# A change to a kernel

A Trainium2 kernel in raw Bass. Each change is traced through the code before it is run; then its result is given, and at the end why.

## The inputs

From the reference program:

~~~python
kernel_name = 'mk_macaron_d1_jaxref_r8_033e99'
~~~

The reference program's inputs, by name, type and shape:

~~~text
L0_attn_x: float32 [4, 1024, 128]
L0_attn_norm1_w: float32 [128]
L0_attn_in_proj_w: float32 [548, 128]
L0_attn_conv_w: float32 [288, 4]
L0_attn_conv_b: float32 [288]
L0_attn_A_log: float32 [4, 16]
L0_attn_dt_bias: float32 [4]
L0_attn_D: float32 [4]
L0_attn_out_proj_w: float32 [128, 256]
L0_attn_norm2_w: float32 [128]
L0_attn_gate_w: float32 [352, 128]
L0_attn_up_w: float32 [352, 128]
L0_attn_down_w: float32 [128, 352]
L0_ffn_sw1: float32 [128, 256]
L0_ffn_sw2: float32 [128, 256]
L0_ffn_sw3: float32 [256, 128]
L0_ffn_ew1: float32 [8, 128, 256]
L0_ffn_ew2: float32 [8, 128, 256]
L0_ffn_ew3: float32 [8, 256, 128]
L0_ffn_rw: float32 [128, 8]
L0_ffn_rb: float32 [8]
~~~

## The kernel

This version passes the check below. Parts that the changes do not touch are left out, as marked.

~~~python
import numpy as np
import concourse.bass as bass
from concourse import mybir
from contextlib import ExitStack
F32 = mybir.dt.float32
F32R = mybir.dt.float32r
U32 = mybir.dt.uint32
I16 = mybir.dt.int16
BF16 = mybir.dt.bfloat16
ALU = mybir.AluOpType
ACT = mybir.ActivationFunctionType
P = 128
TOK = 4096
BT = 512
NB = TOK // BT
TT = BT // P
HID = 256
NE = 8
NT = 2 * TOK // P + NE
NPAIR = NT // 2
STRIDE = TOK + P
DUMMY = NE * STRIDE
ROW = P + 2
XIN = 8
YRING = 4
GROUP = 16
EARLY = 5
# ... lines 28 to 52 left out
        self.eng, self.sem, self.per, self.turn, self.k = eng, sem, per, turn, 0
# ... lines 54 to 68 left out
def macaron(nc, A, out):
    ctx = ExitStack()
    with ctx:
# ... lines 72 to 80 left out
        ident = sb("ident", [P, P])
# ... lines 82 to 94 left out
        x_tiles = part(0, [P, XIN, ROW])
        xt_more = arena[:, used[0] - XIN * ROW:used[0] - XIN * ROW + 2 * BT].rearrange("p (a b) -> p a b", a=2)
        y_out = part(0, [P, YRING, 2, P])
        hid_t = part(0, [P, 2, BT])
# ... lines 99 to 121 left out
                arena[:, 0:NB * TT * 2 * P].rearrange("p (r t c) -> p r t c", r=NB, t=TT))
        xt = sb("xt", [P, 2, BT])
        xt_at = (xt[:, 0, :], xt[:, 1, :], xt_more[:, 0, :], xt_more[:, 1, :])
        xt_hi = sb("xt_hi", [P, 2, 2 * P], F32R)
        xt_lo = sb("xt_lo", [P, 2, 2 * P], F32R)
        silu_a = sb("silu_a", [P, 2, BT])
        hid = sb("hid", [P, 2, 2, BT])
        xr = sb("xr", [P, BT])
        logits = sb("logits", [P, TT, NE])
        top = sb("top", [P, TT, 8])
        top_i = sb("top_i", [P, TT, 8], U32)
        top_f = sb("top_f", [P, TT, 2])
        gap = sb("gap", [P, TOK // P])
        gap_tanh = sb("gap_tanh", [P, TOK // P])
        share = sb("share", [P, 2, TOK // P])
        hot = sb("hot", [P, 2, 2, TT * NE])
        chosen = sb("chosen", [P, 2, TT * NE], BF16)
        base = sb("base", [P, NB + 1, NE])
        place = sb("place", [P, TT * NE])
        placed = sb("placed", [P, 2 * TT, NE])
        pos_f = sb("pos_f", [P, 2 * TT])
        pos = sb("pos", [P, NB, 2 * TT], U32)
        pad_row = sb("pad_row", [P, NE], U32)
        small = sb("small", [P, 4, NE])
        tile_e = sb("tile_e", [P, NT])
        tile_w = sb("tile_w", [P, NT], U32)
        row_f = sb("row_f", [P, NT])
        row_at = sb("row_at", [P, NT], U32)
        dest = sb("dest", [P, NT], U32)
        ps_a = ps("ps_a", [P, 2, BT])
        ps_b = ps("ps_b", [P, 2, BT])
        ps_go = ps("ps_go", [P, 2, BT])
        ps_tr = ps("ps_tr", [P, 2, BT])
# ... lines 155 to 160 stand in the diff
        pow_in = sb("pow_in", [P, 3])
        w_tap = sb("w_tap", [P, TAPS, DI])
        w_bc = sb("w_bc", [P, 2 * DS])
        w_z = sb("w_z", [P, DI])
        w_dt = sb("w_dt", [P, P])[:, :]
        w_out = sb("w_out", [P, 2, P])
        w_gate = sb("w_gate", [P, FF])
        w_up = sb("w_up", [P, FF])
        w_down = sb("w_down", [P, FC, P])
        restart = sb("restart", [P, CB, CH], BF16)
        restart_small = sb("restart_small", [P, TT, CT])
        causal = sb("causal", [P, CT, NH, CH], BF16)
        own_head = sb("own_head", [P, DI])
        halo_zero = sb("halo_zero", [P, TAPS - 1])
        zt = part(1, [P, TAPS - 1 + BT])
        zn = part(1, [P, TT, P])
        us = sb("us", [P, 2, 2, BT])[:, :, :, :]
        zs = sb("zs", [P, 2, 2, BT])[:, :, :, :]
        t_all = part(1, [P, 6, BT])
        t_more = hid.rearrange("p a b c -> p (a b) c")
        t0, t1, t2, t3 = ((t_all[:, n, :], t_more[:, n, :]) for n in range(4))
        t4 = (t_all[:, 4, :], silu_a[:, 0, :])
        t5 = t_all[:, 5, :]
        t6 = (xt[:, 0, :], xt[:, 1, :])
        t7 = sb("t7", [P, BT])[:, :]
        hn = silu_a[:, 1, :].rearrange("p (t d) -> p t d", t=TT)
        taps_in = us.rearrange("p a b c -> p (a b c)")[:, 0:TAPS * (DI + 2 * DS)].rearrange("p (k c) -> p k c", k=TAPS)
        columns_in = zs.rearrange("p a b c -> p (a b c)")[:, 0:IN_COLS]
        cfs = part(1, [P, 2, BT])
        bf = sb("bf", [P, TT, CT * P])[:, :, :]
        cfx = sb("cfx", [P, TT, CT * NH * CH])[:, :, :]
        decay = sb("decay", [P, 2, TT, CT * CT + CT + 2])
# ... lines 193 to 226 left out
        banks = [pair[:, k, :] for pair in (ps_a, ps_b, ps_go, ps_tr) for k in range(2)]
# ... lines 228 to 244 left out
        scattered = sem("scattered")
        tile_in = [sem(f"tile_in{i}") for i in range(XIN)]
        y_stored = [sem(f"y_stored{i}") for i in range(YRING)]
# ... lines 248 to 261 left out
        logits_read = sem("logits_read")
# ... lines 263 to 268 left out
        rank_read = sem("rank_read")
# ... lines 270 to 280 left out
        hi_ready = sem("hi_ready")
        lo_ready = sem("lo_ready")
# ... lines 283 to 289 left out
        answer_ready = sem("answer_ready")
# ... lines 291 to 317 left out
        def after(eng, semaphore, value):
            if not (isinstance(value, int) and value <= 0):
                eng.wait_ge(semaphore, value)
# ... lines 321 to 323 left out
        def early(block):
            return block if block and SQ * block[0] + block[1] < EARLY else None
# ... lines 326 to 336 left out
        def _(sp):
# ... lines 338 to 369 left out
            for call in range(2):
# ... lines 371 to 377 left out
                sp.wait_ge(scattered, 16 * 2 * TOK // P * (call + 1))
                sp.wait_ge(b_ps_ready, 2 * NB * (call + 1))
                for i in range(NT):
                    if i and i % GROUP == 0:
                        at += list(table(mybir.EngineType.SP, row_at, i, min(GROUP, NT - i), DUMMY))
                    if i >= XIN:
                        sp.wait_ge(t_ps_ready, call * NPAIR + (i - XIN) // 2 + 1)
                        sp.wait_ge(dest_ready, call * NPAIR + (i - XIN) // 2 + 1)
                    sp.dma_start(x_tiles[:, i % XIN, :], xs[bass.ds(at[i], P), :]).then_inc(tile_in[i % XIN], 16)
                for r in range(YRING):
                    sp.wait_ge(y_stored[r], 32 * (NPAIR // YRING) * (call + 1))
# ... lines 389 to 551 left out
                do(dt_sum, at(-2))
                do(bc_spread, at(-3))
                do(route_scatter, early(at(-9)), 3)
                do(gated_output, at(-4), 0)
            in_order(body)
        def pool_route_const(pool):
            pool.iota(iota[:, :], pattern=[[0, TT], [1, NE]], base=0, channel_multiplier=0,
                      allow_small_or_imprecise_dtypes=True).then_inc(route_const, 1)
            pool.iota(rows[:, :, P + 1], pattern=[[2 * P, TOK // P]], base=0, channel_multiplier=2,
                      allow_small_or_imprecise_dtypes=True).then_inc(route_const, 1)
            pool.iota(region[:, :], pattern=[[STRIDE, NE]], base=0, channel_multiplier=0,
                      allow_small_or_imprecise_dtypes=True).then_inc(route_const, 1)
            pool.iota(base[:, 0, :], pattern=[[STRIDE, NE]], base=0, channel_multiplier=0,
                      allow_small_or_imprecise_dtypes=True).then_inc(route_const, 1)
            pool.iota(tile_iota[:, :], pattern=[[1, NT]], base=0, channel_multiplier=0,
                      allow_small_or_imprecise_dtypes=True).then_inc(route_const, 1)
            pool.iota(tile_row[:, :], pattern=[[P, NT]], base=0, channel_multiplier=0,
                      allow_small_or_imprecise_dtypes=True).then_inc(route_const, 1)
            pool.memset(fill[:, 0:P], 0.0).then_inc(route_const, 1)
            pool.memset(fill[:, P:P + 1], -1.0).then_inc(route_const, 1)
            pool.memset(fill[:, P + 1:P + 2], float(4 * TOK)).then_inc(route_const, 1)
            pool.memset(ones[:, :], 1.0).then_inc(rank_const, 1)
            pool.memset(earlier[:, :], 1.0).then_inc(rank_const, 1)
            pool.wait_ge(rank_const, 2)
            pool.affine_select(out=earlier[:, :], in_=earlier[:, :], compare_op=ALU.is_gt, fill=0.0, base=0,
                               pattern=[[1, P]], channel_multiplier=-1).then_inc(rank_const, 1)
        def pool_rstd(pool, own, turn, blocks=1):
            at = slice(turn % NB, turn % NB + blocks)
            pool.wait_ge(mv_ready, turn + blocks)
            own.step(pool.tensor_scalar(var_eps[:, at, :], mv[:, at, :, 1], LN_EPS, None, ALU.add))
            own.settle()
            pool.tensor_tensor(rstd[:, at, :], var_eps[:, at, :], minus_half[:, 0:blocks, :], ALU.pow).then_inc(rstd_ready, blocks)
        def pool_scatter(pool, turn, which=range(2 * TT)):
# ... lines 585 to 590 stand in the diff
            pool.wait_ge(combined, NB)
            pool.iota(rows[:, :, P + 1], pattern=[[2 * P, TOK // P]], base=0, channel_multiplier=2,
                      allow_small_or_imprecise_dtypes=True).then_inc(tokens_again, 1)
        def pool_answers(pool, call, p):
            pair = call * NPAIR + p
            pool.wait_ge(dest_ready, pair + 1)
            pool.wait_ge(answer_ready, pair + 1)
            for j in range(2):
                i = 2 * p + j
                pool.indirect_dma_start(ys, bass.IndirectOffsetOnAxis(dest[:, i:i + 1], 0),
                                        y_out[:, p % YRING, j, :], None, bounds_check=2 * TOK - 1,
                                        oob_is_err=False).then_inc(y_stored[p % YRING], 16)
        def pool_ffn(pool, own, call):
            if call == 0:
                pool_rstd(pool, own, 0)
                pool_route_const(pool)
                pool_rstd(pool, own, 1)
                for n in range(NB):
                    pool_scatter(pool, n)
                    if n == 0:
                        pool_rstd(pool, own, 2, 2)
                    if n == 1:
                        pool_rstd(pool, own, 4, 4)
                pool_clear_features(pool)
                pool_mixer_const(pool)
            else:
                for n in range(EARLY, NB):
                    pool_rstd(pool, own, NB + n)
                for n in range(EARLY, NB):
                    pool_scatter(pool, NB + n)
            for p in range(NPAIR):
                pool_answers(pool, call, p)
        @block.gpsimd
        def _(pool):
            own = Own(pool, own_pool)
            pool.memset(ident[:, :], 0.0).then_inc(ident_ready, 1)
            pool.memset(minus_half[:, :, :], -0.5).then_inc(ident_ready, 1)
            pool.wait_ge(ident_ready, 2)
            pool.affine_select(out=ident[:, :], in_=ident[:, :], compare_op=ALU.not_equal, fill=1.0, base=0,
# ... lines 630 to 633 left out
        def act_mixer_const(act):
            act.wait_ge(conv_in, 32)
            act.activation(w_dt.rearrange("p (h c) -> p h c", h=NH),
                           columns_in[:, IN_COLS - NH:].rearrange("p (h a) -> p h a", a=1).broadcast_to([P, NH, 2 * DS]),
                           ACT.Copy).then_inc(mixer_const_act, 1)
            act.activation(w_bc[:, :], columns_in[:, 2 * DI:2 * DI + 2 * DS], ACT.Copy).then_inc(mixer_const_act, 1)
        def act_mixer(act):
# ... lines 641 to 663 left out
            def zt_copy(b, q):
# ... lines 665 to 673 left out
                halo_own.step(act.activation(zt[:, 0:TAPS - 1], halo, ACT.Copy))
                halo_own.settle()
                halo_own.step(act.activation(zt[:, TAPS - 1:], pb["zt"], ACT.Copy, scale=col[:, C_NORM1:C_NORM1 + 1]))
# ... lines 677 to 687 left out
            def bc_copy(b, q):
# ... lines 689 to 691 left out
                act.activation(bc_raw[:, :], pb["bc"][:, 0:TAPS - 1 + P], ACT.Copy).then_inc(bc_raw_ready, 1)
# ... lines 693 to 709 left out
            def theta(b, q):
# ... lines 711 to 713 left out
                act.activation(t2[q], t1[q], ACT.Copy, scale=root_a[:, :])
# ... lines 715 to 735 left out
            def arctan(b, q):
# ... lines 737 to 739 left out
                act.activation(t2[q], t2[q], ACT.Copy, scale=float(1 / np.pi)).then_inc(turns_ready, 1)
# ... lines 741 to 748 left out
            def tm_copy(b, q, k):
# ... lines 750 to 753 left out
                act.activation(tm[:, k % 2, :], pb["tm"][k][:, 0:DI + P], ACT.Copy).then_inc(tm_ready, 1)
            def hnt_copy(b, q):
# ... lines 756 to 758 left out
                act.activation(hnt, pb["hnt"], ACT.Copy, scale=col[:, C_NORM2:C_NORM2 + 1]).then_inc(hnt_ready, 1)
# ... lines 760 to 765 left out
            def c_places(b, q):
# ... lines 767 to 770 left out
                for h in range(NH):
                    rows_of = slice(h * CH, (h + 1) * CH)
                    act.activation(cfx[rows_of].rearrange("p t (j h c) -> p t j h c", j=CT, h=NH)[:, :, :, h, :],
                                   t6[q][rows_of].rearrange("p (t j c) -> p t j c", t=TT, j=CT), ACT.Copy).then_inc(cfx_ready, 1)
# ... lines 775 to 800 left out
                do(dt_parts, at(-4))
                do(softplus_exp, at(-4))
                do(tm_copy, at(-6), 2)
                do(softplus_ln, at(-4))
                do(z_norm, at(-3))
                do(tm_copy, at(-6), 3)
                do(bc_copy, at(-4))
            in_order(body)
        def act_w_hi(act, e):
            act.wait_ge(experts_in[e // 4], 32)
            act.activation(up_hi[:, e, :], w_raw[:, e, :], ACT.Copy).then_inc(w_hi_ready, 1)
        def act_route_xt(act, n, answers):
            act.wait_ge(rx_ps_ready, n + 1)
            if n:
                act.wait_ge(logits_ps_ready, NB + n)
            act.activation(xr[:, :], answers, ACT.Copy).then_inc(rx_ready, 1)
        def act_xt(act, turn):
            act.wait_ge(xt_ps_ready, turn + 1)
            if turn >= 4:
                act.wait_ge(b_ps_ready, 2 * (turn - 3))
            act.activation(xt_at[turn % 4], ps_t, ACT.Copy).then_inc(xt_ready, 1)
        def act_silu(act, turn, k):
            step = 2 * turn + k
            act.wait_ge(a_ps_ready, step + 1)
            if step >= 2:
                act.wait_ge(hid_done, step - 1)
            act.activation(silu_a[:, k, :], ps_a[:, k, :], ACT.Silu).then_inc(silu_done, 1)
        def act_tanh(act, call):
            act.wait_ge(gap_ready, NB * (call + 1))
            act.activation(gap_tanh[:, :], gap[:, :], ACT.Tanh, scale=0.5).then_inc(tanh_ready, 1)
        def act_split(act, call, p):
            pair = call * NPAIR + p
# ... lines 833 to 839 stand in the diff
            if pair >= 2:
                act.wait_ge(hid_e_done, pair - 1)
            act.activation(silu_a[:, p % 2, :].rearrange("p (j h) -> p j h", j=2), ps_pair[p % 2][:, :, 0:HID],
                           ACT.Silu).then_inc(silu_e_done, 1)
        def act_hid_t(act, call, p):
            pair = call * NPAIR + p
            act.wait_ge(ht_ps_ready, pair + 1)
            if pair >= 2:
                act.wait_ge(y_ps_ready, pair - 1)
            act.activation(hid_t[:, p % 2, :], ps_d, ACT.Copy).then_inc(ht_ready, 1)
# ... lines 850 to 864 stand in the diff
            act_experts(act, 0)
        def act_ffn_again(act):
            act_xt(act, NB)
# ... lines 868 to 876 stand in the diff
        def act_experts(act, call):
            act_tanh(act, call)
            act_split(act, call, 0)
            act_split(act, call, 1)
            for p in range(-1, NPAIR):
                if p + 1 < NPAIR:
                    act_silu_e(act, call, p + 1)
                if p >= 0:
                    act_hid_t(act, call, p)
                if p + 3 < NPAIR:
                    act_split(act, call, p + 3)
        @block.scalar
        def _(act):
            act_ffn(act)
            act.wait_ge(mixer_const, MIXER_CONST)
            act_mixer(act)
            act_ffn_again(act)
        def dve_mixer_const(dve):
            dve.wait_ge(conv_in, 32)
            for k in range(TAPS):
                r = dve.tensor_tensor(w_tap[:, k, :], taps_in[:, k, 0:DI], columns_in[:, DI:2 * DI], ALU.mult)
            r.then_inc(mixer_const_dve, 1)
        def dve_mixer(dve, combine, ffn_own):
            own = Own(dve, own_dve_front)
            def step(instruction):
                own.step(instruction)
                own.settle()
            def chunks(t):
                return t.rearrange("p (c n) -> p c n", c=CB)
            def tile_chunks(t):
                return t.rearrange("p (t j c) -> p t j c", t=TT, j=CT)
            def flat(small):
# ... lines 909 to 1080 left out
            def route_rows(b, q):
                dve_norm(dve, NB + SQ * b + q)
            def route_choice(b, q):
                dve_route(dve, ffn_own, NB + SQ * b + q, pb["rl"])
            def route_places(b, q):
                dve_places(dve, ffn_own, NB + SQ * b + q, pb["rk"])
# ... lines 1087 to 1133 left out
        def dve_norm(dve, turn):
            dve.wait_ge(mv_ready, turn + 1)
            dve.wait_ge(rstd_ready, turn + 1)
            if turn == NB:
                dve.wait_ge(tokens_again, 1)
            for t in range(TT):
                at = turn % NB * TT + t
                r = dve.tensor_scalar(rows[:, at, 0:P], x[:, at, :], mv[:, turn % NB, t, 0:1], rstd[:, turn % NB, t:t + 1],
                                      ALU.subtract, ALU.mult)
            r.then_inc(rows_ready, 1)
        def dve_route(dve, own, turn, answers=ps_r):
            n = turn % NB
            dve.wait_ge(logits_ps_ready, turn + 1)
            dve.tensor_tensor(logits[:, :, :], answers[:, 0:TT * NE].rearrange("p (t e) -> p t e", t=TT),
                              rb[:, :].rearrange("p (a e) -> p a e", a=1).broadcast_to([P, TT, NE]),
                              ALU.add).then_inc(logits_read, 1)
            dve.wait_ge(logits_read, turn + 1)
            for t in range(TT):
                r = dve.max(top[:, t, :], logits[:, t, :])
            own.step(r)
            own.settle()
            for t in range(TT):
                r = dve.max_index(top_i[:, t, :], top[:, t, :], logits[:, t, :])
            own.step(r)
            dve.tensor_tensor(gap[:, block_tiles(n)], top[:, :, 0], top[:, :, 1], ALU.subtract).then_inc(gap_ready, 1)
            own.settle()
            own.step(dve.tensor_copy(top_f[:, :, :], top_i[:, :, 0:2]))
            own.step(dve.tensor_copy(rows[:, block_tiles(n), P], top_i[:, :, 0]))
            own.settle()
            shape = [P, 2, TT, NE]
            own.step(dve.tensor_tensor(hot[:, turn % 2, :, :].rearrange("p k (t e) -> p k t e", t=TT),
                                       iota[:, :].rearrange("p (a t e) -> p a t e", a=1, t=TT).broadcast_to(shape),
                                       top_f[:, :, :].rearrange("p t (k a) -> p k t a", a=1).broadcast_to(shape),
                                       ALU.is_equal))
            own.settle()
            dve.tensor_tensor(chosen[:, turn % 2, :], hot[:, turn % 2, 0, :], hot[:, turn % 2, 1, :],
                              ALU.add).then_inc(chosen_ready, 1)
        def dve_places(dve, own, turn, answers=ps_k):
            n = turn % NB
            dve.wait_ge(rank_ps_ready, turn + 1)
            own.step(dve.tensor_tensor(place[:, :].rearrange("p (t e) -> p t e", t=TT),
                                       answers[:, 0:TT * NE].rearrange("p (t e) -> p t e", t=TT),
                                       base[:, n:n + 1, :].broadcast_to([P, TT, NE]), ALU.add))
            dve.tensor_tensor(base[:, n + 1, :], base[:, n, :], answers[:, TT * NE:TT * NE + NE], ALU.add).then_inc(rank_read, 1)
            own.settle()
            own.step(dve.tensor_tensor(placed[:, :, :].rearrange("p (k t) e -> p k (t e)", k=2), hot[:, turn % 2, :, :],
                                       place[:, :].rearrange("p (a c) -> p a c", a=1).broadcast_to([P, 2, TT * NE]), ALU.mult))
            own.settle()
            own.step(dve.reduce_sum(pos_f[:, :], placed[:, :, :], axis=mybir.AxisListType.X))
            own.settle()
            dve.tensor_copy(pos[:, n, :], pos_f[:, :]).then_inc(pos_ready, 1)
        def dve_tiles(dve, own, call):
            dve.wait_ge(rank_read, NB * (call + 1))
# ... lines 1187 to 1195 left out
            own.step(dve.tensor_scalar(skip, steps, -float(P), float(STRIDE), ALU.mult, ALU.add))
            own.settle()
            shape = [P, NT, NE]
            own.step(dve.tensor_tensor(past, tile_iota[:, :].rearrange("p (t a) -> p t a", a=1).broadcast_to(shape),
                                       ends.rearrange("p (a e) -> p a e", a=1).broadcast_to(shape), ALU.is_ge))
            own.settle()
            own.step(dve.tensor_tensor(skipped, past, skip.rearrange("p (a e) -> p a e", a=1).broadcast_to(shape), ALU.mult))
            own.settle()
            own.step(dve.reduce_sum(row_f[:, :], skipped, axis=mybir.AxisListType.X))
            own.settle()
            own.step(dve.tensor_tensor(row_f[:, :], row_f[:, :], tile_row[:, :], ALU.add))
            own.settle()
            dve.tensor_scalar(row_at[:, :], row_f[:, :], float(DUMMY), None, ALU.min).then_inc(tiles_ready, 1)
            own.step(dve.reduce_sum(tile_e[:, :], past, axis=mybir.AxisListType.X))
            own.settle()
            dve.tensor_scalar(tile_w[:, :], tile_e[:, :], float(NE - 1), None, ALU.min).then_inc(which_ready, 1)
        def dve_hid(dve, turn, k):
            step = 2 * turn + k
            dve.wait_ge(silu_done, step + 1)
            dve.wait_ge(b_ps_ready, step + 1)
            if turn >= 2:
                dve.wait_ge(down_ps_ready, turn - 1)
            dve.tensor_tensor(hid[:, turn % 2, k, :], silu_a[:, k, :], ps_b[:, k, :], ALU.mult).then_inc(hid_done, 1)
        def dve_shared(dve, turn):
            n = turn % NB
            dve.wait_ge(down_ps_ready, turn + 1)
            dve.tensor_tensor(x[:, block_tiles(n), :], x[:, block_tiles(n), :],
                              ps_d.rearrange("p (t d) -> p t d", t=TT), ALU.add).then_inc(shared_added, 1)
        def dve_gates(dve, own, call):
            dve.wait_ge(tanh_ready, call + 1)
            own.step(dve.tensor_scalar(share[:, 0, :], gap_tanh[:, :], 0.25, 0.25, ALU.mult, ALU.add))
            own.step(dve.tensor_scalar(share[:, 1, :], gap_tanh[:, :], -0.25, 0.25, ALU.mult, ALU.add))
# ... lines 1228 to 1234 stand in the diff
                dve.wait_ge(tile_in[i % XIN], 16 * ((call * NT + i) // XIN + 1))
                r = dve.scalar_tensor_tensor(dest[:, i:i + 1], x_tiles[:, i % XIN, P:P + 1], tile_e[:, i:i + 1],
                                             x_tiles[:, i % XIN, P + 1:P + 2], ALU.not_equal, ALU.add)
            r.then_inc(dest_ready, 1)
        def dve_hid_e(dve, call, p):
            pair = call * NPAIR + p
            dve.wait_ge(silu_e_done, pair + 1)
            if pair >= 2:
                dve.wait_ge(ht_ps_ready, pair - 1)
            dve.tensor_tensor(hid[:, p % 2, 0, :].rearrange("p (j h) -> p j h", j=2),
                              silu_a[:, p % 2, :].rearrange("p (j h) -> p j h", j=2), ps_pair[p % 2][:, :, HID:],
                              ALU.mult).then_inc(hid_e_done, 1)
        def dve_answer(dve, call, p):
            pair = call * NPAIR + p
# ... lines 1249 to 1255 stand in the diff
                for t in range(TT):
                    at = n * TT + t
                    r = dve.scalar_tensor_tensor(x[:, at, :], y_in[call][:, n % BACK[call], t, k * P:(k + 1) * P], share[:, k, at:at + 1],
                                                 x[:, at, :], ALU.mult, ALU.add)
                if k == 0:
                    own.step(r)
                    own.settle()
            r.then_inc(combined, 1)
        def dve_ffn(dve, own):
            def arrived(n):
                dve.wait_ge(block_in[n], 16)
            arrived(0)
            dve_stats(dve, own, 0)
            dve_norm(dve, 0)
            arrived(1)
            dve_stats(dve, own, 1)
            dve.wait_ge(small_in, 32)
            dve.wait_ge(route_const, ROUTE_CONST)
            dve_route(dve, own, 0)
            dve_norm(dve, 1)
            dve_places(dve, own, 0)
            for m in (2, 3):
                arrived(m)
                dve_stats(dve, own, m)
            dve_route(dve, own, 1)
            arrived(4)
            dve_stats(dve, own, 4)
            dve_places(dve, own, 1)
            for m in range(5, NB):
# ... lines 1285 to 1304 stand in the diff
                    dve_w_lo(dve, n)
            dve_mixer_const(dve)
            dve_experts(dve, own, 0)
        def dve_ffn_again(dve, own):
            dve.wait_ge(mixer_done, NB)
            late = range(EARLY, NB)
            for n in late:
                dve_stats(dve, own, NB + n)
# ... lines 1313 to 1329 stand in the diff
            dve_gates(dve, own, call)
            dve_split(dve, call, 0)
            dve_split(dve, call, 1)
            for p in range(-1, NPAIR + 1):
                if p + 1 < NPAIR:
                    dve_hid_e(dve, call, p + 1)
                if p >= 1:
                    dve_answer(dve, call, p - 1)
                if p + 3 < NPAIR:
                    dve_split(dve, call, p + 3)
            own.settle()
        @block.vector
        def _(dve):
            own = Own(dve, own_dve)
            dve_ffn(dve, own)
            dve_mixer(dve, lambda n: dve_combine(dve, own, 0, n), own)
            dve_ffn_again(dve, own)
            for n in range(NB):
                dve_combine(dve, own, 1, n)
        def pe_mixer_const(pe):
            pe.wait_ge(mixer_const, MIXER_CONST)
            pe.wait_ge(mixer_const_dve, 1)
            pe.wait_ge(mixer_const_act, 2)
            pe.wait_ge(wm_in, 96)
        def pe_mixer(pe):
            def transposes(target, source):
                for t in range(TT):
                    r = pe.transpose(target[:, t * P:(t + 1) * P], source(t), ident[:, :])
                return r
            def projected(target, weights, taps):
                for k in range(taps):
                    shift = k if taps > 1 else TAPS - 1
# ... lines 1362 to 1397 left out
            def project_bc(b, q):
# ... lines 1399 to 1401 left out
                after(pe, rx_ready, min(n - 4, EARLY))
# ... lines 1403 to 1406 left out
            def bc_tokens(b, q):
# ... lines 1408 to 1412 left out
                pe.transpose(pb["bct"][:, 0:P], bc_silu[:, :], ident[:, :]).then_inc(bct_ps_ready, 1)
            def bc_features(b, q):
# ... lines 1415 to 1419 left out
                after(pe, rx_ready, min(n - 3, EARLY))
                transposes(pb["rep_b"], lambda t: bc_rep[:, 2 * t].rearrange("p r n -> p (r n)"))
                transposes(pb["rep_c"], lambda t: bc_rep[:, 2 * t + 1].rearrange("p r n -> p (r n)")).then_inc(rep_ps_ready, 1)
            def token_major(b, q, k):
# ... lines 1424 to 1431 left out
                if k == 3:
                    after(pe, silu_z_done[0], min(n + 2, NB))
                    after(pe, logits_read, NB + min(n - 3, EARLY))
# ... lines 1435 to 1440 left out
                for p in range(2):
                    pe.transpose(pb["tm"][k][:, p * P:(p + 1) * P], us[:, q, p, k * P:(k + 1) * P], ident[:, :])
                pe.transpose(pb["tm"][k][:, DI:DI + P], bf[:, k, (CT - 1) * P:CT * P], ident[:, :]).then_inc(tm_ps_ready, 1)
# ... lines 1444 to 1502 left out
            def out_project(b, q):
# ... lines 1504 to 1506 left out
                after(pe, rank_read, NB + min(n - 3, EARLY))
# ... lines 1508 to 1518 left out
            def gate_up(b, q, c):
# ... lines 1520 to 1527 left out
                if c == 1:
# ... lines 1529 to 1531 left out
                    after(pe, logits_read, NB + min(n - 2, EARLY))
                if c == 2:
                    after(pe, silu_g_done, FC * n + 2)
                    after(pe, rep_b_read, min(n + 3, NB))
                    after(pe, rx_ready, min(n - 1, EARLY))
# ... lines 1537 to 1556 left out
            def route_logits(b, q):
# ... lines 1558 to 1560 left out
                pe_route_logits(pe, n, pb["rl"])
            def route_rank(b, q):
# ... lines 1563 to 1565 left out
                pe_rank(pe, NB + n, pb["rk"])
# ... lines 1567 to 1602 left out
        def pe_xt(pe, turn):
            pe.wait_ge(rows_ready, turn + 1)
            after(pe, xt_ready, turn)
            for t in range(TT):
                r = pe.transpose(ps_t[:, t * P:(t + 1) * P], rows[:, turn % NB * TT + t, 0:P], ident[:, :])
            r.then_inc(xt_ps_ready, 1)
        def pe_route_xt(pe, n, answers):
            pe.wait_ge(rows_ready, NB + n + 1)
            for t in range(TT):
                r = pe.transpose(answers[:, t * P:(t + 1) * P], rows[:, n * TT + t, 0:P], ident[:, :])
            r.then_inc(rx_ps_ready, 1)
        def pe_route_logits(pe, n, answers):
            pe.wait_ge(rx_ready, n + 1)
            for t in range(TT):
                r = pe.matmul(answers[:, t * NE:(t + 1) * NE], xr[:, t * P:(t + 1) * P], rw[:, :], start=True, stop=True)
            r.then_inc(logits_ps_ready, 1)
        def pe_logits(pe, turn):
            pe.wait_ge(xt_ready, turn + 1)
            after(pe, logits_read, turn)
            for t in range(TT):
                r = pe.matmul(ps_r[:, t * NE:(t + 1) * NE], xt_at[turn % 4][:, t * P:(t + 1) * P], rw[:, :], start=True, stop=True)
            r.then_inc(logits_ps_ready, 1)
        def pe_rank(pe, turn, answers=ps_k):
            pe.wait_ge(chosen_ready, turn + 1)
            m = chosen[:, turn % 2, :]
            pe.matmul(answers[:, 0:TT * NE], earlier[:, :], m, start=True, stop=False)
            for t in range(1, TT):
                pe.matmul(answers[:, t * NE:TT * NE], ones[:, :], m[:, 0:(TT - t) * NE], start=False, stop=(t == TT - 1))
            for t in range(TT):
                r = pe.matmul(answers[:, TT * NE:TT * NE + NE], ones[:, :], m[:, t * NE:(t + 1) * NE],
                              start=(t == 0), stop=(t == TT - 1))
            r.then_inc(rank_ps_ready, 1)
        def pe_up(pe, turn, k):
            step = 2 * turn + k
            if step >= 2:
                pe.wait_ge(silu_done, step - 1)
                pe.wait_ge(hid_done, step - 1)
            pe.matmul(ps_a[:, k, :], w_shared[:, k * P:(k + 1) * P], xt_at[turn % 4], start=True,
                      stop=True).then_inc(a_ps_ready, 1)
            pe.matmul(ps_b[:, k, :], w_shared[:, HID + k * P:HID + (k + 1) * P], xt_at[turn % 4], start=True,
                      stop=True).then_inc(b_ps_ready, 1)
        def pe_down(pe, turn):
            pe.wait_ge(hid_done, 2 * turn + 2)
            after(pe, shared_added, turn)
            for t in range(TT):
                for k in range(2):
                    r = pe.matmul(ps_d[:, t * P:(t + 1) * P], hid[:, turn % 2, k, t * P:(t + 1) * P], w_shared_down[:, k, :],
                                  start=(k == 0), stop=(k == 1))
# ... lines 1651 to 1661 stand in the diff
            pe.wait_ge(lo_ready, pair + 1)
            after(pe, hid_e_done, pair - 1)
            for j in range(2):
                hi = up_hi[:, bass.ds(which[2 * p + j], 1), :].rearrange("p a h -> p (a h)")
                lo = up_lo[:, bass.ds(which[2 * p + j], 1), :].rearrange("p a h -> p (a h)")
                target = ps_pair[p % 2][:, j, :]
                mine = slice(j * P, (j + 1) * P)
                pe.matmul(target, xt_hi[:, p % 2, mine], hi, start=True, stop=False)
                pe.matmul(target, xt_hi[:, p % 2, mine], lo, start=False, stop=False)
                r = pe.matmul(target, xt_lo[:, p % 2, mine], hi, start=False, stop=True)
            r.then_inc(up_e_ps_ready, 1)
        def pe_hid_t(pe, call, p):
            pair = call * NPAIR + p
            pe.wait_ge(hid_e_done, pair + 1)
            after(pe, ht_ready, pair)
            for j in range(2):
                for k in range(2):
                    at = (2 * j + k) * P
                    r = pe.transpose(ps_d[:, at:at + P], hid[:, p % 2, 0, at:at + P], ident[:, :])
            r.then_inc(ht_ps_ready, 1)
# ... lines 1682 to 1692 stand in the diff
        def pe_ffn(pe):
            pe_xt(pe, 0)
            pe.wait_ge(small_in, 32)
            pe_logits(pe, 0)
# ... lines 1697 to 1719 stand in the diff
            pe.wait_ge(mixer_done, NB)
            pe.wait_ge(rank_read, NB + EARLY)
            pe_xt(pe, NB)
            pe_xt(pe, NB + 1)
            for n in range(NB + 1):
# ... lines 1725 to 1747 stand in the diff
            pe.wait_ge(which_ready, call + 1)
            which = list(table(mybir.EngineType.PE, tile_w, 0, GROUP, NE - 1))
            pe.wait_ge(shared_added, first + NB)
            if call == 0:
                pe.wait_ge(w_lo_ready, NE)
                pe.wait_ge(experts_down_in, 16 * NE)
            pe_tiles_t(pe, call, 0)
            pe_tiles_t(pe, call, 1)
            for p in range(-1, NPAIR + 1):
                if p + 1 < NPAIR:
                    if p >= 0 and 2 * (p + 1) % GROUP == 0:
                        which += list(table(mybir.EngineType.PE, tile_w, 2 * (p + 1), min(GROUP, NT - 2 * (p + 1)), NE - 1))
                    pe_up_e(pe, call, p + 1, which)
                if 0 <= p < NPAIR:
                    pe_hid_t(pe, call, p)
                if p >= 1:
                    pe_down_e(pe, call, p - 1, which)
                if p + 3 < NPAIR:
                    pe_tiles_t(pe, call, p + 3)
        @block.tensor
        def _(pe):
            pe.wait_ge(ident_ready, 3)
            pe_ffn(pe)
            pe_mixer_const(pe)
            pe_mixer(pe)
            pe_ffn_again(pe)
_OUT_SHAPE = (NSEQ, SEQ, P)
def kernel(**inputs):
    import concourse.bacc as bacc
    from concourse.bass_utils import run_bass_kernel_spmd as run
    arrays = laid_out(inputs)
    nc = bacc.Bacc("TRN2", target_bir_lowering=False, num_devices=1)
# ... lines 1780 to 1810 left out
~~~

## The check

Each version is built for the chip and then run in the instruction-level simulator with its race detector on. The run must end, and the outputs must be finite and agree with the reference within bounds. A version can fail by a data race, a semaphore race, a deadlock, NaN or inf, wrong values, a read of memory that it has not written, or a refusal by the build. The simulator fills memory that was never written with NaN and refuses most reads of bytes that still belong to an earlier tile.

## Change 1, to the kernel above

~~~diff
--- before.py
+++ after.py
@@ -155,6 +155,11 @@
         ps_pair = (ps_a, ps_b)
         ps_d, ps_k = ps_go[:, 0, :], ps_go[:, 1, :]
         ps_t, ps_r = ps_tr[:, 0, :], ps_tr[:, 1, :]
+        ps_turn = (ps_k, ps_t, ps_r)
+        def ps_tiles(p):
+            return ps_turn[(2 * p + 1) % 3][:, 0:2 * P]
+        def ps_answers(p):
+            return ps_turn[(2 * p + 2) % 3][:, 0:2 * P]
         col = sb("col", [P, NCOL])
         root_a = sb("root_a", [P, 1])
         root_a_inv = sb("root_a_inv", [P, 1])
@@ -585,6 +590,8 @@
             n = turn % NB
             pool.wait_ge(pos_ready, turn + 1)
             for i in which:
+                if turn >= NB and i % 2 == 0:
+                    pool.wait_ge(scattered, 16 * (turn * 2 * TT + i))
                 pool.indirect_dma_start(xs, bass.IndirectOffsetOnAxis(pos[:, n, i:i + 1], 0),
                                         rows[:, n * TT + i % TT, :], None).then_inc(scattered, 16)
         def pool_rows_again(pool):
@@ -833,7 +840,7 @@
             act.wait_ge(t_ps_ready, pair + 1)
             if pair >= 2:
                 act.wait_ge(up_e_ps_ready, pair - 1)
-            act.activation(xt_hi[:, p % 2, :], ps_tr[:, p % 2, 0:2 * P], ACT.Copy).then_inc(hi_ready, 1)
+            act.activation(xt_hi[:, p % 2, :], ps_tiles(p), ACT.Copy).then_inc(hi_ready, 1)
         def act_silu_e(act, call, p):
             pair = call * NPAIR + p
             act.wait_ge(up_e_ps_ready, pair + 1)
@@ -850,15 +857,15 @@
         def act_ffn(act):
             act_xt(act, 0)
             act_xt(act, 1)
+            act_xt(act, 2)
             act.wait_ge(shared_in, 48)
             act.activation(w_shared_down[:, :, :], w_shared_down[:, :, :], ACT.Copy, scale=0.5).then_inc(shared_down_ready, 1)
             for n in range(NB + 1):
                 if n:
                     act_silu(act, n - 1, 0)
-                if n + 2 < NB:
-                    act_xt(act, n + 2)
-                if n:
                     act_silu(act, n - 1, 1)
+                if n + 3 < NB:
+                    act_xt(act, n + 3)
                 if n < NB:
                     act_w_hi(act, n)
             act_mixer_const(act)
@@ -868,9 +875,9 @@
             act_xt(act, NB + 1)
             for n in range(NB):
                 act_silu(act, NB + n, 0)
+                act_silu(act, NB + n, 1)
                 if EARLY + n < NB:
                     act_route_xt(act, EARLY + n, ps_t)
-                act_silu(act, NB + n, 1)
                 if n + 2 < NB:
                     act_xt(act, NB + n + 2)
             act_experts(act, 1)
@@ -1228,7 +1235,7 @@
         def dve_split(dve, call, p):
             pair = call * NPAIR + p
             dve.wait_ge(hi_ready, pair + 1)
-            dve.tensor_tensor(xt_lo[:, p % 2, :], ps_tr[:, p % 2, 0:2 * P], xt_hi[:, p % 2, :].bitcast(F32),
+            dve.tensor_tensor(xt_lo[:, p % 2, :], ps_tiles(p), xt_hi[:, p % 2, :].bitcast(F32),
                               ALU.subtract).then_inc(lo_ready, 1)
             for j in range(2):
                 i = 2 * p + j
@@ -1249,7 +1256,7 @@
             dve.wait_ge(y_ps_ready, pair + 1)
             if p >= YRING:
                 dve.wait_ge(y_stored[p % YRING], 32 * (call * (NPAIR // YRING) + p // YRING))
-            dve.tensor_copy(y_out[:, p % YRING, :, :], ps_k[:, 0:2 * P].rearrange("p (j d) -> p j d", j=2)).then_inc(answer_ready, 1)
+            dve.tensor_copy(y_out[:, p % YRING, :, :], ps_answers(p).rearrange("p (j d) -> p j d", j=2)).then_inc(answer_ready, 1)
         def dve_combine(dve, own, call, n):
             dve.wait_ge(block_in[n], 16 * (call + 2))
             for k in range(2):
@@ -1285,20 +1292,21 @@
                 arrived(m)
                 dve_stats(dve, own, m)
             dve_norm(dve, 2)
+            dve_norm(dve, 3)
+            dve_route(dve, own, 2)
             dve_w_lo(dve, 0)
             for n in range(1, NB + 2):
+                if n + 1 < NB:
+                    dve_places(dve, own, n + 1)
+                if n + 3 < NB:
+                    dve_norm(dve, n + 3)
                 if n + 2 < NB:
-                    dve_norm(dve, n + 2)
-                if n + 1 < NB:
-                    dve_route(dve, own, n + 1)
+                    dve_route(dve, own, n + 2)
                 if n <= NB:
                     dve_hid(dve, n - 1, 0)
-                if n + 1 < NB:
-                    dve_places(dve, own, n + 1)
-                if n + 2 == NB:
+                    dve_hid(dve, n - 1, 1)
+                if n + 1 == NB:
                     dve_tiles(dve, own, 0)
-                if n <= NB:
-                    dve_hid(dve, n - 1, 1)
                 if n >= 2:
                     dve_shared(dve, n - 2)
                 if n < NB:
@@ -1313,17 +1321,18 @@
             for n in late:
                 dve_norm(dve, NB + n)
             for n in range(NB + 1):
+                late = EARLY + n
                 if n < NB:
                     dve_hid(dve, NB + n, 0)
-                if 1 <= n <= NB - EARLY:
-                    dve_places(dve, own, NB + EARLY + n - 1)
+                if EARLY <= late - 2 < NB:
+                    dve_places(dve, own, NB + late - 2)
+                if EARLY <= late - 1 < NB:
+                    dve_route(dve, own, NB + late - 1)
                 if n < NB:
                     dve_hid(dve, NB + n, 1)
                 if n:
                     dve_shared(dve, NB + n - 1)
-                if n < NB - EARLY:
-                    dve_route(dve, own, NB + EARLY + n)
-                if n == NB - EARLY:
+                if late - 2 == NB - 1:
                     dve_tiles(dve, own, 1)
             dve_experts(dve, own, 1)
         def dve_experts(dve, own, call):
@@ -1651,11 +1660,12 @@
             r.then_inc(down_ps_ready, 1)
         def pe_tiles_t(pe, call, p):
             pair = call * NPAIR + p
-            after(pe, lo_ready, pair - 1)
+            if p >= 5:
+                pe.wait_ge(answer_ready, pair - 4)
             for j in range(2):
                 i = 2 * p + j
                 pe.wait_ge(tile_in[i % XIN], 16 * ((call * NT + i) // XIN + 1))
-                r = pe.transpose(ps_tr[:, p % 2, j * P:(j + 1) * P], x_tiles[:, i % XIN, 0:P], ident[:, :])
+                r = pe.transpose(ps_tiles(p)[:, j * P:(j + 1) * P], x_tiles[:, i % XIN, 0:P], ident[:, :])
             r.then_inc(t_ps_ready, 1)
         def pe_up_e(pe, call, p, which):
             pair = call * NPAIR + p
@@ -1682,11 +1692,12 @@
         def pe_down_e(pe, call, p, which):
             pair = call * NPAIR + p
             pe.wait_ge(ht_ready, pair + 1)
-            after(pe, answer_ready, pair)
+            if p + 2 >= NPAIR:
+                pe.wait_ge(answer_ready, pair - 2)
             for j in range(2):
                 for k in range(2):
                     at = (2 * j + k) * P
-                    r = pe.matmul(ps_k[:, j * P:(j + 1) * P], hid_t[:, p % 2, at:at + P],
+                    r = pe.matmul(ps_answers(p)[:, j * P:(j + 1) * P], hid_t[:, p % 2, at:at + P],
                                   w_down_e[:, bass.ds(which[2 * p + j], 1), k, :].rearrange("p a d -> p (a d)"),
                                   start=(k == 0), stop=(k == 1))
             r.then_inc(y_ps_ready, 1)
@@ -1697,23 +1708,25 @@
             pe_xt(pe, 1)
             pe.wait_ge(rank_const, 3)
             pe_rank(pe, 0)
+            pe_logits(pe, 1)
             for n in range(NB + 1):
                 if n + 1 < NB:
-                    pe_logits(pe, n + 1)
+                    pe.wait_ge(rank_read, n + 1)
+                    pe_rank(pe, n + 1)
+                if n == 0:
+                    pe_xt(pe, 2)
+                if n + 2 < NB:
+                    pe_logits(pe, n + 2)
                 if n == 1:
                     pe.wait_ge(shared_in, 48)
                     pe.wait_ge(shared_down_ready, 1)
                 if n:
                     pe_up(pe, n - 1, 0)
-                if n + 1 < NB:
-                    pe.wait_ge(rank_read, n + 1)
-                    pe_rank(pe, n + 1)
-                if n + 2 < NB:
-                    pe_xt(pe, n + 2)
-                if n:
                     pe_up(pe, n - 1, 1)
                 if n >= 2:
                     pe_down(pe, n - 2)
+                if n + 3 < NB:
+                    pe_xt(pe, n + 3)
             pe_down(pe, NB - 1)
             pe_experts(pe, 0)
         def pe_ffn_again(pe):
@@ -1725,23 +1738,23 @@
                 late = EARLY + n
                 if n < NB:
                     pe_up(pe, NB + n, 0)
+                if EARLY <= late - 2 < NB:
+                    pe.wait_ge(rank_read, NB + late - 2)
+                    pe_rank(pe, NB + late - 2)
+                if EARLY <= late - 1 < NB:
+                    pe.wait_ge(logits_read, NB + late - 1)
+                    pe_route_logits(pe, late - 1, ps_r)
+                if n < NB:
+                    pe_up(pe, NB + n, 1)
                 if late < NB:
                     pe.wait_ge(xt_ready, NB + n + 2)
                     pe_route_xt(pe, late, ps_t)
-                if 0 <= n - 1 < NB - EARLY:
-                    pe.wait_ge(rank_read, NB + late - 1)
-                    pe_rank(pe, NB + late - 1)
-                if n < NB:
-                    pe_up(pe, NB + n, 1)
-                if late < NB:
-                    pe.wait_ge(logits_read, NB + late)
-                    pe_route_logits(pe, late, ps_r)
+                if n:
+                    pe_down(pe, NB + n - 1)
                 if n + 2 < NB:
                     if late < NB:
                         pe.wait_ge(rx_ready, late + 1)
                     pe_xt(pe, NB + n + 2)
-                if n:
-                    pe_down(pe, NB + n - 1)
             pe_experts(pe, 1)
         def pe_experts(pe, call):
             first = call * NB
~~~

### Trace

1. The diff in order.
- `ps_turn`, `ps_tiles(p)`, `ps_answers(p)`: expert tiles and answers rotate over banks `ps_k`, `ps_t`, `ps_r`.
- `pool_scatter`: wait on `scattered` for turns >= NB, even i.
- `act_split`: reads `ps_tiles(p)`.
- `act_ffn`, `act_ffn_again`: `act_xt` one turn earlier, silus paired.
- `dve_split`, `dve_answer`: new bank views.
- `dve_ffn`, `dve_ffn_again`: norm, route, places and tiles reordered.
- `pe_tiles_t`: `lo_ready` wait removed, `answer_ready` wait for p >= 5.
- `pe_down_e`: `answer_ready` wait only for the last two pairs.
- `pe_ffn`, `pe_ffn_again`: matching reorder.

2. Bank rotation. NT = 64 + 8 = 72, so NPAIR = 36. Tiles banks for p = 0..5 are t, k, r, t, k, r; answer banks are r, t, k, r, t, k. PE loop p runs `pe_down_e(p-1)` in bank (2p)%3, then `pe_tiles_t(p+3)` in bank (2p+1)%3. A bank returns after three writes. Each half of `ps_tr` and `ps_go` is 512 fp32, one 2 KiB bank, so the three are separate.

3. Can `pe_down_e(p-1)` overwrite tiles still being read? Its bank last held tiles(p+1). In the same trip `pe_up_e(p+1)` comes first with `pe.wait_ge(lo_ready, pair + 1)`. That count comes from `dve_split`, which itself waited for `hi_ready`, so both readers are finished. Example: p=1, answers(0) in r, previously tiles(2), `lo_ready >= 3`. The end differs, since no `pe_up_e(36)` runs. Pair 34 uses bank 70%3 = 1, whose last occupant is answers(31); `answer_ready >= 32` covers it. Pair 35 waits 33 and reuses answers(32). Pair 33, at p=34, still follows `pe_up_e(35)`.

4. Can `pe_tiles_t(q)` overwrite an unread answer? Its bank last held answers(q-5). For q=5: r, answers(0), wait `pair - 4` = 1. For q=35: answers(30), wait 31. q=3 follows tiles(0) in t, covered by `pe_up_e(0)` and `lo_ready >= 1`; q=4 follows tiles(1) in k, covered by `pe_up_e(1)`. The removed `lo_ready` wait is therefore replaced. The same indices hold with the call 1 offset.

5. First entry into the banks. Tiles(0) takes t: in call 0 `pe_logits(7)` waited `xt_ready >= 8`. Tiles(1) takes k and tiles(2) takes r: PE waits `which_ready`, issued by `dve_tiles` after `rank_read` reached NB*(call+1); DVE had also waited on `logits_read` in each route. In call 1 the last `ps_t` reader is `act_xt(15)`. The chain is `shared_added >= 16`, down(15), `hid_done`, silu(15), which stands behind `act_xt(15)` on the ACT queue; the Trainium skill states that queue is strict FIFO. On leaving call 0, the last answers sit in r, t and k rather than only k. Mixer work starts from DVE output queued behind `dve_experts`, whose answers are stored before the combine waits can pass; the mixer's exact first bank waits are left out.

6. Does the expert loop deadlock? PE p=2 waits for answer(0) before tiles(5). DVE p=1 runs hid_e(2), answer(0), split(4). hid_e(2) needs up_e(2), and answer(0) needs down_e(0); both are in PE p=1. At the general trip tiles(p+3) asks for answer(p-2), whose DVE predecessors need only PE trips up to p-1. The y-ring waits ask for still earlier answers. No cycle.

7. Call 0 prologue. PE: logits(0), xt(1), rank(0), logits(1), then n=0: rank(1), xt(2), logits(2), xt(3). DVE: route 0, norm 1, places 0, route 1, places 1, norm 2, norm 3, route 2, w_lo 0. rank(1) needs `chosen_ready >= 2` from route 1; xt(2) needs `rows_ready >= 3`; logits(2) needs `xt_ready >= 3`, given by the third `act_xt` placed before `shared_in`; route 2 follows. norm 3 needs `rstd_ready >= 4`, which Pool gives after scatter(0), hence after places 0. w_lo 0 needs ACT's xt(3) then w_hi(0), served by PE n=0.

8. Middle and end of call 0. n=1: PE rank(2), logits(3), up(0), xt(4); DVE places 2, norm 4, route 3, hid(0); ACT silu(0) twice, xt(4) after `b_ps_ready >= 2`. That count protects `xt_at[0]`, since logits(0) and up(0) precede it on PE. norm 4 needs Pool's rstd(4,4), behind scatter(1), whose places 1 is already issued. n=2 adds down(0) after both hid(1) waits are already ahead of nothing DVE withholds: it asks only `hid_done >= 2`. n=6 runs places 7; n=7 runs `dve_tiles`, needing `rank_read >= 8`, already reached.

9. Are the two-slot `chosen` and `hot` safe with route a turn ahead? route(3) writes slot 1 after places(2); places(1), which waited for rank(1), came earlier. route(4) follows places(3), and rank(2) was awaited by places(2). Slots hold. `ps_r` keeps `logits_read` waits, and `ps_k` keeps `rank_read` waits.

10. Call 1. n=0: PE up(8), route_xt(5), xt(10) after `rx_ready >= 6`; ACT silu pair, route_xt(5), xt(10). n=1: PE logits for turn 13, up(9,1), route_xt(6), down(8), xt(11); DVE hid(9,0), route(13), hid(9,1), shared(8). n=2: rank(13), logits turn 14; DVE places(13), route(14). n=4: rank(15), DVE places(15), then tiles. The single `xr` is guarded: route_xt(6) waits `logits_ps_ready >= 14`, issued earlier in PE n=1. Last up(15,0) has no `xt_ready` wait, but `silu_done >= 29` stands behind `act_xt(15)` on ACT.

11. `pool_scatter`: turn 8, i=0 waits 16*64 = 1024, exactly call 0's 64 scatters. Turn 13, i=2 waits 16*106. Equal to all issued so far when parts run ascending, so the value cannot be met early. The mixer's partition of `which` shows only `early(at(-9)), 3`; the other calls are left out. `dve_tiles` scratch placement is also left out.

12. Forecast. No certain fault emerges. The riskiest new access is `pe_down_e` overwriting a tiles bank without its former answer wait; `pe.wait_ge(lo_ready, pair + 1)` in the same trip's `pe_up_e` closes it, and the tail wait closes the last pairs. Residual risk lies in hidden mixer ordering. A pass is forecast.

Verdict before the run: it passes the check (chance of passing: 83 in 100).

### Result

The version passed the check.

## Why change 1 passed

A near version deadlocked:

~~~text
DeadlockException: Deadlock detected!
simulate(): machine quiescent with 24 timeline(s) still parked — deadlock:
  core 0 I-1592: parked on SemWait { wait: SyncWait { sync_type: semaphore, id: 150, ant_name: Some("pos_ready"), wait_mode: sem_ge_imm, wait_value: Some(2), wait_reg: None }, receive_overhead_ns: 8 }
  core 0 I-3265: parked on SemWait { wait: SyncWait { sync_type: semaphore, id: 139, ant_name: Some("xt_ps_ready"), wait_mode: sem_ge_imm, wait_value: Some(3), wait_reg: None }, receive_overhead_ns: 8 }
[cut]
~~~

From that version to this one:

~~~diff
--- before.py
+++ after.py
@@ -1710,9 +1710,10 @@
             pe_rank(pe, 0)
             pe_logits(pe, 1)
-            pe_xt(pe, 2)
             for n in range(NB + 1):
                 if n + 1 < NB:
                     pe.wait_ge(rank_read, n + 1)
                     pe_rank(pe, n + 1)
+                if n == 0:
+                    pe_xt(pe, 2)
                 if n + 2 < NB:
                     pe_logits(pe, n + 2)
~~~

The prologue could break where PE transposes the third block. `pe_xt(pe, 2)` waits for `rows_ready` >= 3, given by `dve_norm(dve, 2)`. DVE issues that only after `dve_places(dve, own, 1)`, which waits for `rank_ps_ready` >= 2, the count of `pe_rank(pe, 1)`.

In the near version `pe_xt(pe, 2)` stood ahead of the loop, so before `pe_rank(pe, n + 1)` at n = 0. PE waited for the norm, DVE waited for the rank, and each stood first on its own queue. The message fits: `pos_ready` at 2 is the wait of Pool's scatter of turn 1, which needs places 1; `xt_ps_ready` at 3 is the wait of `act_xt(act, 2)`. The printed part does not show PE's and DVE's own parked waits; the code gives them.

Here `if n == 0:` puts the transpose after the rank. Rank 1 needs only `rank_read` >= 1 (places 0) and `chosen_ready` >= 2 (route 1), both ahead of places 1 on DVE. Places 1 then runs, norm 2 follows and xt(2) proceeds. The kernel before the change had the same order: `pe_xt(pe, n + 2)` followed `pe_rank(pe, n + 1)`.

The deciding rule is the code's: a wait must not stand ahead, on its own queue, of the instruction its producer needs. A run on a chip is not run.

The trace in hindsight. The forecast was right. Step 7 decided it: it ran rank(1) before xt(2) and put places 1 before norm 2, though it did not say that the opposite PE order closes a cycle.

Step 1 is false in "`act_ffn`, `act_ffn_again`: `act_xt` one turn earlier": in `act_ffn_again` the line stays `act_xt(act, NB + n + 2)`, and only the silus and `act_route_xt` change places. Step 10 uses the true order.

Recounted, the banks of steps 2 to 4, the waits 32, 33 and 31, and step 11's 1024 and 16*106 agree with the code. Steps 5 and 11 rested on left-out mixer lines and on `dve_tiles` scratch; the pass settles these for the simulator only.

To carry over. When work for a later block is moved ahead in one engine's queue, follow its wait to the producer and check what that producer's own queue waits for before it: none of that may be issued by the first engine after the moved instruction.
